# A change to a kernel

A Trainium2 kernel in raw Bass. Each change is traced through the code before it is run; then its result is given, and at the end why.

## The inputs

From the reference program:

~~~python
kernel_name = 'mk_vit_tower_d2_tok_img768_r4_0a89f5'
~~~

The reference program's inputs, by name, type and shape:

~~~text
x: float32 [8, 64, 112, 112]
L0_tok_W: float32 [192, 576]
L0_tok_b: float32 [192]
L0_attn_W_qkv: float32 [192, 576]
L0_attn_W_proj: float32 [192, 192]
L0_attn_b_proj: float32 [192]
L0_attn_temp: float32 [8, 1, 1]
L0_ffn_fc1_w: float32 [768, 192]
L0_ffn_fc1_b: float32 [768]
L0_ffn_fc2_w: float32 [192, 768]
L0_ffn_fc2_b: float32 [192]
L0_ffn_gate_pair: float32 [6, 2, 192]
L0_ffn_atom_in_w: float32 [5, 768, 192]
L0_ffn_atom_in_b: float32 [5, 768]
L0_ffn_atom_out_w: float32 [5, 192, 768]
L0_ffn_atom_out_b: float32 [5, 192]
L0_ffn_balance_bias: float32 [6, 2]
L1_attn_Wq: float32 [192, 192]
L1_attn_Wk: float32 [192, 192]
L1_attn_Wv: float32 [192, 192]
L1_attn_Wu: float32 [192, 192]
L1_attn_Wg: float32 [36, 192]
L1_attn_Wo: float32 [192, 192]
L1_attn_prior_mu: float32 [1, 1, 12, 16]
L1_attn_prior_log_tau: float32 [1, 1, 12, 1]
L1_ffn_ln_w: float32 [192]
L1_ffn_w_router: float32 [192, 16]
L1_ffn_wi: float32 [16, 192, 768]
L1_ffn_wo: float32 [16, 768, 192]
~~~

## The kernel

This version passes the check below. Parts that the changes do not touch are left out, as marked.

~~~python
from contextlib import ExitStack
import numpy as np
import concourse.bass as bass
from concourse import mybir
ALU = mybir.AluOpType
ACT = mybir.ActivationFunctionType
AX = mybir.AxisListType
F32 = mybir.dt.float32
U32 = mybir.dt.uint32
B, CIN, IMG = 8, 64, 112
D = 192
DH = D // 2
# ... lines 13 to 15 left out
NC = L // T
NQ = NC // 4
# ... lines 18 to 22 left out
HL, HD = 12, 16
# ... lines 24 to 30 left out
TPASS = 4
# ... lines 32 to 39 left out
GROUPS = {
# ... lines 41 to 44 left out
    "sums": "ug usum uprod sraw gates cum",
# ... lines 46 to 49 left out
def pack_plan():
    return [
# ... lines 52 to 57 left out
        ("ident", 128, 128), ("tri", T, T), ("ones", 128, 128), ("zeros", 128, ROW),
        ("reset", T, E * NC), ("cos", T, NC * HD // 2), ("sin", T, NC * HD // 2), ("pos", T, NC),
# ... lines 60 to 71 left out
        self.sem, self.names, self.at = sem, names.split(), 0
    def mark(self, instruction, name):
        assert self.names[self.at % len(self.names)] == name, (name, self.names, self.at)
        instruction.then_inc(self.sem, 1)
        self.at += 1
    def value(self, done, name):
        return done * len(self.names) + self.names.index(name) + 1
def build_tower(nc, xin, packed, out, rows, wi, wo_e, nb=B):
    where, total = pack_columns()
    ctx = ExitStack()
    with ctx:
# ... lines 83 to 93 left out
        def spread(ap, axis, n):
            ap = ap.unsqueeze(axis)
            shape = list(ap.shape)
            shape[axis] = n
            return ap.broadcast_to(shape)
# ... lines 99 to 102 left out
        ident, tri, ones, zeros = w("ident"), w("tri"), w("ones"), w("zeros")
        cos = w("cos").rearrange("p (c d) -> p c d", d=HD // 2)
        sin = w("sin").rearrange("p (c d) -> p c d", d=HD // 2)
        eps_ln, eps_rms = w("eps")[:, 0:1], w("eps")[:, 1:2]
        U = sb("U", [128, STAGE_COLUMNS])
# ... lines 108 to 171 left out
        gates = stage("gates", [T, NC, 2 * HL])
        es = sb("es", [T, 2 * HL, NC])
# ... lines 174 to 185 left out
        o3 = stage("o3", [T, 4, HL, 3, HD])
# ... lines 187 to 189 left out
        v3 = stage("v3", [T, 4, HL, 3, HD])
        qT = stage("qT", [128, 3, 3, T])
        kT = stage("kT", [128, 3, T])
        state = sb("state", [128, 2, 3, 4, 3 * HD])
# ... lines 194 to 196 left out
        osq = U[0:T, o3_at + 3 * HL * 3 * HD:o3_at + 3 * HL * 3 * HD + 2 * D].rearrange("p (c n) -> p c n", c=2)
# ... lines 198 to 228 left out
        S = {n: sem(n) for n in (
            "held packed_in atoms_in piece_in x_in0 x_in1 leads_given slots_kept "
            "conv_done conv_out xg_ready gram_read xh_ready turned xt_ready mix_done bias_in att_rsum h1_ready "
            "fc1_done gelu_done patches_done h2_ready ug_done ug_out gates_kept before_kept us_done uprod_done s_kept "
# ... lines 233 to 241 left out
        aB = Steps(sem("scalar_mix"), "norm exp")
# ... lines 243 to 245 left out
        dE = Steps(sem("vector_class"), "h xc prod sq sum pre nmax nrec log max min diff flag0 flag1 p1 p "
                                        "diag0 diag1 flags sel bias0 bias out0 out1 out2 out3 out4 out5 out6 out7 res")
        aE = Steps(sem("scalar_class"), "xcT hidT norm exp gelu")
# ... lines 249 to 252 left out
        dG = Steps(sem("vector_sums"), "max maxT diag shift scan0 scan1 excl sum eps einv al be0 be ga0 ga1 ga")
        pG = Steps(sem("tensor_sums"), "maxT max sums")
        aG = Steps(sem("scalar_sums"), "exp gates state0")
# ... lines 256 to 266 left out
        dR = Steps(sem("vector_route"), "scale max shift eq first lowest onehot psum prob prs keepp scan excl prio "
                                        "under keep pz pos posx")
        aR = Steps(sem("scalar_route"), "exp")
        pR = Steps(sem("tensor_route"), "sums")
        dS = Steps(sem("vector_setup"), "vsum vmean vmid pad state sel xcT slots gsq gss nmax nrec gate router tau taumu s0 s1 s2 invt")
# ... lines 272 to 284 left out
        def hold(eng):
            eng.sem_inc(S["held"], 1)
# ... lines 287 to 292 left out
        def _(sp):
# ... lines 294 to 297 left out
            sp.dma_start(rows[0:1, :], zeros[0:1, :]).then_inc(S["rows_written"], 16)
# ... lines 299 to 364 left out
        def _(pe):
# ... lines 366 to 369 left out
            def turn(q, p, first=0):
                pe.wait_ge(S["xt_ready"], 2 * q + p + 1)
                pe.wait_ge(S["xh_ready"], 2 * q + p + 1)
                for j in range(2):
                    for k in range(2):
                        t = tr(PS[0:DH, first + p, (2 * k + j) * T:(2 * k + j + 1) * T],
                               xh[:, 2 * p + j, k * DH:(k + 1) * DH], ident[0:T, 0:T])
                t.then_inc(S["turned"], 1)
# ... lines 378 to 383 left out
            def zero(bk, p, n):
                mm(bank(bk, p, n), zeros[0:T, 0:p], zeros[0:T, 0:n], start=True, stop=False, skip_group_check=True)
# ... lines 386 to 409 left out
            def zero_sums():
                for k in range(3):
                    mm(PS[:, 7, k * GRAM_AT:(k + 1) * GRAM_AT], zeros[0:T, 0:128], zeros[0:T, 0:GRAM_AT],
# ... lines 413 to 489 left out
            def front(b, after=None):
# ... lines 491 to 496 left out
                def stage_c(i, more):
                    q = b * (TPASS * NQ) + i
                    g = b * NQ + i
                    for p in range(2):
                        pe.wait_ge(S["xt_ready"], 2 * q + p + 3)
                        pe.wait_ge(S["h1_ready"], 2 * g + p + 1)
                        tile_pair(p, 6 + p, xT, mix, D).then_inc(S["mix_done"], 1)
                        if more:
                            turn(q + 1, p)
                for p in range(2):
                    turn(b * (TPASS * NQ), p)
# ... lines 508 to 554 left out
                def fc1_of(i, freed=lambda: None):
                    q = b * (TPASS * NQ) + NQ + i
                    g = b * NQ + i
                    pe.wait_ge(S["xt_ready"], 2 * q + 4)
# ... lines 559 to 572 left out
                def turn_next(i):
                    q = b * (TPASS * NQ) + NQ + i + 1
                    for p in range(2):
                        pe.wait_ge(S["xt_ready"], 2 * q + p + 1)
# ... lines 577 to 632 left out
                    route_sums(after)
                fc1_of(1, ordered)
                turn_next(1)
                class_turned()
                class_hidden()
                filled(0)
                fc2_of(1)
                class_back()
                fc1_of(2, hidden_read)
                turn_next(2)
                class_flags()
                filled(1)
                fc2_of(2)
                fc1_of(3, flags_read)
                turn_next(3)
                class_out(0)
                filled(2)
                fc2_of(3)
                fc1_of(4, first_half_read)
                turn_next(4)
                filled(3)
                fc2_of(4)
                fc1_of(5)
                turn_next(5)
                class_out(1)
                filled(4)
                fc2_of(5)
                fc1_of(NQ - 1, second_half_read)
                filled(NQ - 1)
                fc2_of(NQ - 1, lambda: [turn(b * (TPASS * NQ) + 2 * NQ, p) for p in range(2)])
                def stage_f(i, more):
                    q = b * (TPASS * NQ) + 2 * NQ + i
                    g = b * NQ + i
                    for p in range(2):
                        pe.wait_ge(S["xt_ready"], 2 * q + p + 3)
                        pe.wait_ge(S["ug_out"], 2 * g + p + 1)
                        tile_pair(p, 2 + p, xT, halves["wug"], GU).then_inc(S["ug_done"], 1)
                        if more:
                            turn(q + 1, p)
                    pe.wait_ge(S["uprod_done"], g + 1)
                    for c in range(4):
                        pe.wait_ge(S["ug_out"], 2 * g + c // 2 + 3)
                        mm(bank(4 + c, T, D), tri, ug[:, c, 0:D], start=True, stop=False)
                        pe.wait_ge(S["before_kept"], b + 4 * g + c + 1)
                        mm(bank(4 + c, T, D), ones[0:T, 0:T], usum[:, c, :], start=False, stop=True)\
                            .then_inc(S["us_done"], 1)
# ... lines 679 to 698 stand in the diff
                    g = b * NQ + i
                    pe.wait_ge(S["xt_ready"], 2 * q + c // 2 + 3)
                    if c == 0:
                        pe.wait_ge(S["xt_ready"], 2 * q + 4)
                    if c == 2:
                        pe.wait_ge(S["o_out"], 4 * g + 1)
                    for k in range(2):
                        m = mm(bank(2 + c, T, 2 * D), xT[:, k, c, :], halves["wqkv"][:, k, 0:2 * D],
                               start=k == 0, stop=k == 1)
                    m.then_inc(S["qk_done"], 1)
                    for k in range(2):
                        m = mm(PS[0:T, (6, 0)[c // 2], (c % 2) * D:(c % 2 + 1) * D], xT[:, k, c, :],
                               halves["wqkv"][:, k, 2 * D:3 * D], start=k == 0, stop=k == 1)
                    if c % 2 == 1:
                        m.then_inc(S["v_done"], 1)
                def turn_part(c, n, bk):
                    for k in range(3):
                        t = tr(PS[:, bk, k * T:(k + 1) * T],
                               qk[:, c, n * HL + 4 * k:n * HL + 4 * k + 4, :].rearrange("p h d -> p (h d)"),
                               ident[0:T, 0:T])
                    return t
                def turn_routed(n, p):
                    router_turn(b, n, p, 6, xh)
                def logits(n, x=xT):
                    router_logits(b, n, 6, x)
                def turn_keys(i, c):
                    g = b * NQ + i
                    pe.wait_ge(S["qk_ready"], 4 * g + c + 5)
                    if c == 0:
                        pe.wait_ge(S["v_out"], 2 * g + 1)
                    elif c == 1:
                        pe.wait_ge(S["kt_out"], 4 * g + 1)
                    else:
                        pe.wait_ge(S["qt_out"], 4 * g + c)
                    turn_part(c, 1, 6).then_inc(S["kt_done"], 1)
                def turn_queries(i, c, routed=False):
                    g = b * NQ + i
                    if c and routed:
                        pe.wait_ge(S["rt_xt"], 2 * (g - 2) + c - 1)
                        hold(pe)
                    elif c:
                        pe.wait_ge(S["kt_out"], 4 * g + c + 1)
                    turn_part(c, 0, 6 if c else 1).then_inc(S["qt_done"], 1)
                def turn_outputs(i, p, last=False):
                    g = b * NQ + i
                    pe.wait_ge(S["oln_ready"], 2 * g + p + 1)
# ... lines 745 to 767 left out
                            if c and k == 0:
                                pe.wait_ge(S["s_out"], 16 * g + 4 * (c - 1) + j + 1)
                            lanes = slice(32 * j, 32 * j + 32)
                            m = mm(PS[0:T, 2 + j, k * T:(k + 1) * T], kT[lanes, k, :], qT[lanes, c % 3, k, :],
                                   start=True, stop=True)
                            if k == 2:
                                m.then_inc(S["s_done"], 1)
                def new_state(i, c):
                    g = b * NQ + i
                    pe.wait_ge(S["v3_ready"], 4 * g + c + 5)
                    pe.wait_ge(S["st_out"], 4 * g + c + 1)
                    for k in range(3):
                        for j in range(4):
                            m = mm(PS[32 * j:32 * j + 32, 7, k * 3 * HD:(k + 1) * 3 * HD],
                                   qk[:, c, HL + 4 * k + j, :],
                                   v3[:, c, 4 * k + j, :, :].rearrange("p j d -> p (j d)"),
                                   start=False, stop=False, skip_group_check=True)
                    m.then_inc(S["st_done"], 1)
                def carried(i, c, last, routed=False):
                    g = b * NQ + i
                    pe.wait_ge(S["o_out"], 4 * g + c + 1)
                    if c == 0:
                        pe.wait_ge(S["h3_ready"], 2 * g + 2)
                    if more and not last:
                        conv_chunk(b + 1, i + 1, c, PS[0:T, 1, D:2 * D])
                    if routed and c < 2:
                        pe.wait_ge(S["kt_out"], 4 * g + c + 3)
                        turn_routed(i - 2, c)
                    elif routed and c == 2:
                        pe.wait_ge(S["qt_out"], 4 * g + 4)
                        logits(i - 2)
                    for k in range(3):
                        mm(PS[0:T, k // 2, (k % 2) * 12 * HD:(k % 2 + 1) * 12 * HD], qT[:, c % 3, k, :],
                           state[:, c % 2, k, :, :].rearrange("p j d -> p (j d)"),
                           start=k != 1, stop=False, skip_group_check=True)
                def gram_behind(i):
                    pe.wait_ge(S["st_out"], 4 * (b * NQ + i) + 4)
                    gram_of(b + 1, i)
                def outputs(i, c):
                    g = b * NQ + i
                    for j in range(4):
                        pe.wait_ge(S["s_out"], 16 * g + 4 * c + j + 1)
                        for k in range(3):
                            n = 4 * k + j
                            for at in range(0, T, 32):
                                to = min(at + 32, T)
                                m = mm(PS[at:to, n // 8, (n % 8) * 3 * HD:(n % 8 + 1) * 3 * HD],
# ... lines 815 to 825 stand in the diff
                    turn_keys(i, 0)
                    turn_queries(i, 0)
# ... lines 828 to 833 stand in the diff
                    turn_keys(i, 1)
                    if not first:
                        turn_outputs(i - 1, 1)
                    turn_queries(i, 1)
                    if not first:
                        project_outputs(i - 1, 1)
                    new_state(i, 0)
                    for c in range(1, 4):
                        scores(i, c)
                        if c < 3:
                            turn_keys(i, c + 1)
                        carried(i, c - 1, last, routed)
                        if c < 3:
                            turn_queries(i, c + 1, routed)
                        else:
                            if not last:
                                pe.wait_ge(S["qt_out"], 4 * (b * NQ + i) + 4)
                                if routed:
                                    pe.wait_ge(S["lg_out"], b * NQ + i)
                                turn_pair(i + 1, 0)
                            if more:
                                gram_behind(i)
                        outputs(i, c - 1)
                        if last and c == 3:
                            pe.wait_ge(S["v3_ready"], 4 * (b * NQ + i) + 8)
                            hold(pe)
                            pe.wait_ge(S["st_out"], 4 * (b * NQ + i) + 4)
                            pe.sem_inc(S["st_done"], 1)
                        else:
                            new_state(i, c)
                    if not last:
# ... lines 865 to 872 stand in the diff
                    stage_h(i, routed=True)
                stage_h(NQ - 1, last=True, routed=True)
                if more:
                    chain_mirror(b + 1)
                pe.wait_ge(S["lg_out"], b * NQ + NQ - 1)
                turn_routed(NQ - 2, 0)
                if more:
                    chain_products(b + 1)
                pe.wait_ge(S["rt_xt"], 2 * (b * NQ + NQ - 2) + 1)
                turn_routed(NQ - 2, 1)
                turn_outputs(NQ - 1, 0, last=True)
                logits(NQ - 2, xR)
                if more:
                    chain_logits(b + 1)
                project_outputs(NQ - 1, 0, last=True)
                turn_outputs(NQ - 1, 1, last=True)
                project_outputs(NQ - 1, 1, last=True)
                if more:
                    chain_projected(b + 1)
                    chain_mixing(b + 1)
            conv_stage()
            front(0)
            with pe.Fori(0, nb - 1) as b:
                back(b, more=True)
                front(b + 1, after=b)
            back(nb - 1, more=False)
            last_turned(nb - 1)
            last_logits(nb - 1)
            route_sums(nb - 1)
            with pe.Fori(0, NQ) as i:
                fill(nb - 1, i)
            def turn_rows(e):
                pe.wait_ge(S["moe_x"], e + 1)
                for n in range(4):
                    for k in range(2):
                        m = tr(PS[0:DH, n // 2, (2 * k + n % 2) * 128:(2 * k + n % 2 + 1) * 128],
                               mx[:, n, k * DH:(k + 1) * DH], ident)
                m.then_inc(S["moe_turned"], 1)
            def expert(e, k2, s, more=True):
                pe.wait_ge(S["moe_xt"], e + 1)
                pe.wait_ge(S[f"w1_in{s}"], 16 * k2 + 16)
                for f in range(FT):
                    if f == 4:
                        pe.wait_ge(S["moe_ra"], 3 * e + 1)
                    if f == 5:
                        pe.wait_ge(S["moe_rd"], 3 * e + 1)
# ... lines 919 to 942 left out
        def _(act):
            A = nc.scalar.activation
            act.wait_ge(S["packed_in"], 16)
            give_leads(act, xt_ready=2, ug_out=2, st_out=1, lg_out=1, x_kept=1, out_written=16)
# ... lines 947 to 949 left out
            aS.mark(A(tau[:, :], tau[:, :], ACT.Exp), "tau")
            act.wait_ge(dS.sem, dS.value(0, "invt"))
            def pair_out(q, p, bk):
                act.wait_ge(S["turned"], 2 * q + p + 3)
                A(xT[:, :, 2 * p:2 * p + 2, :], bank(bk, DH, 4 * T).rearrange("p (k c t) -> p k c t", k=2, c=2),
                  ACT.Copy).then_inc(S["xt_ready"], 1)
            def rows_out(q):
                for p in range(2):
                    act.wait_ge(S["turned"], 2 * q + p + 3)
                    A(xT_rows[:, 0, 2 * p:2 * p + 2, :], bank(p, 128, 2 * T).rearrange("p (c t) -> p c t", c=2), ACT.Copy)
                    for low in (0, D - 128):
                        m = A(xT_rows[low:low + D - 128, 1, 2 * p:2 * p + 2, :],
                              PS[0:D - 128, p, 2 * T:4 * T].rearrange("p (c t) -> p c t", c=2), ACT.Copy)
                    m.then_inc(S["xt_ready"], 1)
# ... lines 964 to 982 left out
            def router_rows(b, n, x):
                act.wait_ge(S["rt_xh"], 2 * (b * NQ + n) + 2)
                hold(act)
                A(ch(hx, n, 0, 4), x[:, :, :], ACT.Copy).then_inc(S["x_kept"], 1)
            def router_turned(b, n, p, bk, to):
                act.wait_ge(S["rt_turned"], 2 * (b * NQ + n) + p + 1)
                A(to[:, :, 2 * p:2 * p + 2, :], bank(bk, DH, 4 * T).rearrange("p (k c t) -> p k c t", k=2, c=2),
                  ACT.Copy).then_inc(S["rt_xt"], 1)
            def router_kept(b, n, bk):
                act.wait_ge(S["lg_done"], b * NQ + n + 1)
                hold(act)
                A(lg[:, :, bass.ds(4 * n, 4)].rearrange("p e c -> p c e"),
                  PS[0:T, bk, 4 * T:4 * T + 4 * E].rearrange("p (c e) -> p c e", c=4), ACT.Copy)\
# ... lines 996 to 1006 left out
            def chain_exp(b):
                act.wait_ge(dB.sem, dB.value(b, "rowm"))
                for n in range(2):
                    m = A(att0[:, n, :], att0[:, n, :], ACT.Exp, bias=rowm[:, n:n + 1])
                aB.mark(m, "exp")
            def route_exp(b):
                act.wait_ge(dR.sem, dR.value(b, "shift"))
                aR.mark(A(rtmp[:, :, :], rtmp[:, :, :], ACT.Exp), "exp")
            def front(b, after=None):
# ... lines 1016 to 1018 left out
                def first_normal(i, p):
                    q = b * (TPASS * NQ) + i
# ... lines 1021 to 1033 left out
                def mixed(i):
                    for p in range(2):
                        pair_out(b * (TPASS * NQ) + i, p, p)
# ... lines 1037 to 1043 left out
                xt_out(b * (TPASS * NQ) + NQ - 1)
# ... lines 1045 to 1048 left out
                rows_out(b * (TPASS * NQ) + NQ)
# ... lines 1050 to 1060 left out
                def turned_next(i):
                    rows_out(b * (TPASS * NQ) + NQ + i + 1)
# ... lines 1063 to 1067 left out
                if after is not None:
                    router_kept(after, NQ - 1, 4)
                turned_next(0)
                if after is not None:
                    route_exp(after)
                gelus(1)
                act.wait_ge(pE.sem, pE.value(b, "turned"))
                aE.mark(A(xcT[:, :, 0:NCLS], bank(5, DH, 2 * NCLS).rearrange("p (k n) -> p k n", k=2), ACT.Copy), "xcT")
                turned_next(1)
                if after is not None:
                    act.wait_ge(dR.sem, dR.value(after, "posx"))
                    hold(act)
                act.wait_ge(pE.sem, pE.value(b, "hidden"))
                A(chT[:, 0, :], bank(4, 128, 512), ACT.Copy)
                A(chT[0:96, 1, :], bank(5, 96, 512), ACT.Copy)
                aE.mark(A(chT[96:128, 1, 0:256], PS[96:128, 5, 0:256], ACT.Copy), "hidT")
                act.wait_ge(dE.sem, dE.value(b, "sum"))
                aE.mark(A(csum[:, 2:3], csum[:, 2:3], ACT.Sqrt), "norm")
                act.wait_ge(dE.sem, dE.value(b, "diff"))
                aE.mark(A(cext[:, 1:2], cext[:, 1:2], ACT.Exp), "exp")
                gelus(2)
                turned_next(2)
                act.wait_ge(dE.sem, dE.value(b, "pre"))
                aE.mark(A(chid[:, :, :, :].rearrange("p a k n -> p (a k n)"),
                          cpre[:, :, :].rearrange("p a n -> p (a n)"), ACT.Gelu), "gelu")
                with act.Fori(3, NQ - 1) as i:
                    gelus(i)
                    turned_next(i)
                gelus(NQ - 1)
                left(NQ - 1)
                act.wait_ge(dR3.sem, dR3.value(b, "agg"))
                act.wait_ge(dD.sem, dD.value(b * NQ + NQ - 2, "keep"))
                deviations(2, aR3, slice(0, NC - 4), "sd0")
                xt_out(b * (TPASS * NQ) + 2 * NQ)
                act.wait_ge(dD.sem, dD.value(b * NQ + NQ - 1, "keep"))
                deviations(2, aR3, slice(NC - 4, NC), "sd")
                def ug_to_sbuf(i, more):
                    g = b * NQ + i
                    act.wait_ge(S["uprod_done"], g + 1)
                    act.wait_ge(S["gates_kept"], g + 1)
                    act.wait_ge(S["us_done"], 4 * g + 4)
                    for p in range(2):
                        act.wait_ge(S["ug_done"], 2 * g + p + 1)
                        A(ug[:, 2 * p:2 * p + 2, :], bank(2 + p, T, 2 * GU).rearrange("p (c n) -> p c n", c=2),
                          ACT.Copy).then_inc(S["ug_out"], 1)
                    if more:
# ... lines 1114 to 1126 stand in the diff
                def x_out(n):
                    router_rows(b, n, xh)
                def routed_turned(n, p, to=xT):
                    router_turned(b, n, p, 6, to)
                def logits_kept(n):
                    router_kept(b, n, 6)
                def normal(i, behind=None):
                    q = b * (TPASS * NQ) + 3 * NQ + i
                    if behind is not None:
                        act.wait_ge(S["rt_turned"], 2 * (b * NQ + behind) + 2)
                        act.wait_ge(S["x_kept"], b * NQ + behind + 2)
                        hold(act)
                    for p in range(2):
                        act.wait_ge(S["turned"], 2 * q + p + 1)
                        hold(act)
                        for c in (2 * p, 2 * p + 1):
                            m = A(xh[:, c, :], one(ch(hx, i, c)), ACT.Identity, scale=ch(rs[2], i, c),
                                  bias=ch(nbias, i, c))
                        m.then_inc(S["xh_ready"], 1)
                def v_out(i, p):
                    g = b * NQ + i
                    act.wait_ge(S["v3_ready"], 4 * g + 4)
                    act.wait_ge(S["v_done"], 2 * g + p + 1)
                    A(vs[:, 2 * p:2 * p + 2, :], bank((6, 0)[p], T, 2 * D).rearrange("p (c n) -> p c n", c=2),
                      ACT.Copy).then_inc(S["v_out"], 1)
                def square(i, c):
                    g = b * NQ + i
                    act.wait_ge(S["qk_ready"], 4 * g + c + 5)
                    A(rope1[:, c, :, :], qk[:, c, :, 0:HD], ACT.Square).then_inc(S["squared"], 1)
                def roots(i, p):
                    act.wait_ge(dH.sem, dH.value(b * NQ + i, f"ss{p}"))
                    A(nrm[:, 2 * p:2 * p + 2, :], nrm[:, 2 * p:2 * p + 2, :], ACT.Sqrt).then_inc(S["rn_ready"], 1)
                def keys_turned(i, c):
                    act.wait_ge(S["kt_done"], 4 * (b * NQ + i) + c + 1)
                    A(kT[:, :, :], bank(6, 128, 3 * T).rearrange("p (k t) -> p k t", k=3), ACT.Copy)\
                        .then_inc(S["kt_out"], 1)
                def queries_turned(i, c):
                    act.wait_ge(S["qt_done"], 4 * (b * NQ + i) + c + 1)
                    A(qT[:, c % 3, :, :], bank(6 if c else 1, 128, 3 * T).rearrange("p (k t) -> p k t", k=3), ACT.Copy)\
                        .then_inc(S["qt_out"], 1)
                def state_out(i, c):
                    act.wait_ge(S["st_done"], 4 * (b * NQ + i) + c + 5)
                    for j in range(4):
                        lanes = slice(32 * j, 32 * j + 32)
                        m = A(state[lanes, (c + 1) % 2, :, j, :],
                              PS[lanes, 7, 0:9 * HD].rearrange("p (k d) -> p k d", k=3), ACT.Copy)
# ... lines 1173 to 1176 left out
                def deviation(i, p):
                    act.wait_ge(S["ovar"], 2 * (b * NQ + i) + p + 1)
                    A(ost[:, 2 * p:2 * p + 2, :], ost[:, 2 * p:2 * p + 2, :], ACT.Sqrt, bias=eps_ln[0:T],
                      scale=1.0 / HD).then_inc(S["osd_out"], 1)
                def outputs_turned(i, p, bk):
                    act.wait_ge(S["ot_done"], 2 * (b * NQ + i) + p + 1)
                    A(oT[:, :, 2 * p:2 * p + 2, :], bank(bk, DH, 4 * T).rearrange("p (k c t) -> p k c t", k=2, c=2),
                      ACT.Copy).then_inc(S["ot_out"], 1)
                def stage_h(i, first=False, last=False, routed=False):
# ... lines 1186 to 1195 left out
                    if not first:
                        outputs_turned(i - 1, 0, 1)
                    square(i, 3)
                    if not first:
                        deviation(i - 1, 1)
                    keys_turned(i, 1)
                    roots(i, 1)
                    if not first:
                        outputs_turned(i - 1, 1, 1)
                    queries_turned(i, 1)
                    state_out(i, 0)
                    if not last and not routed:
                        normal(i + 1)
                    keys_turned(i, 2)
                    if routed:
                        routed_turned(i - 2, 0)
                    queries_turned(i, 2)
                    if more:
                        conv_deviation(b + 1, i)
                    state_out(i, 1)
                    if routed:
                        x_out(i - 2)
                    keys_turned(i, 3)
                    if routed:
                        routed_turned(i - 2, 1)
                    queries_turned(i, 3)
                    if routed and not last:
                        normal(i + 1, behind=i - 2)
                    state_out(i, 2)
                    if routed:
                        logits_kept(i - 2)
                    if not last:
                        pair_out(b * (TPASS * NQ) + 3 * NQ + i + 1, 0, 6)
                    if last:
                        deviation_routed(i - 1)
                    square_outputs(i, 0)
                    deviation(i, 0)
                    if not first and not last:
                        deviation_routed(i - 1)
                    if last:
                        act.sem_inc(S["st_out"], 1)
                    else:
                        state_out(i, 3)
                    if not last:
                        pair_out(b * (TPASS * NQ) + 3 * NQ + i + 1, 1, 6)
                act.wait_ge(dR3.sem, dR3.value(b, "nbias"))
# ... lines 1242 to 1247 stand in the diff
                    stage_h(i, routed=True)
                stage_h(NQ - 1, last=True, routed=True)
                routed_turned(NQ - 2, 0, xR)
                x_out(NQ - 2)
                square_outputs(NQ - 1, 1)
                routed_turned(NQ - 2, 1, xR)
                deviation(NQ - 1, 1)
                outputs_turned(NQ - 1, 0, 1)
                logits_kept(NQ - 2)
                if more:
                    chain_norm(b + 1)
                outputs_turned(NQ - 1, 1, 1)
                if more:
                    chain_exp(b + 1)
            with act.Fori(0, NQ) as i:
                conv_deviation(0, i)
            front(0)
            with act.Fori(0, nb - 1) as b:
                back(b, more=True)
                front(b + 1, after=b)
            back(nb - 1, more=False)
            router_deviation(nb - 1, NQ - 1)
            last_turned(nb - 1)
            router_kept(nb - 1, NQ - 1, 4)
            last_root(nb - 1)
            route_exp(nb - 1)
            with act.Fori(0, NQ) as i:
                residual(nb - 1, i)
            def rows_turned(e):
                act.wait_ge(S["moe_turned"], e + 1)
                for p in range(2):
                    m = A(mT[:, :, 256 * p:256 * (p + 1)], bank(p, DH, 512).rearrange("p (k n) -> p k n", k=2),
                          ACT.Copy)
                m.then_inc(S["moe_xt"], 1)
            def hidden(e):
                act.wait_ge(S["moe_o"], 2 * e + 3)
                for f in (0, 2, 4):
                    act.wait_ge(S["moe_f"], 6 * e + f + 7)
                    A(mh[:, f, :], PS[:, 2 + f % 4, :], ACT.Relu).then_inc(S["moe_ra"], 1)
            rows_turned(0)
            with act.Fori(0, E - 1) as e:
                hidden(e)
                rows_turned(e + 1)
            hidden(E - 1)
        @block.vector
        def _(dve):
# ... lines 1294 to 1309 left out
            dS.mark(ts(v_mean, v_mean, -1.0 / HD, None, ALU.mult), "vmean")
            settle(dS, 0, "vmean")
            dS.mark(tt(v_heads, v_heads, spread(v_mean, 3, HD), ALU.add), "vmid")
            dS.mark(nc.vector.memset(qk[:, :, :, :], 0.0), "pad")
            dS.mark(nc.vector.memset(state[:, :, :, :, :], 0.0), "state")
# ... lines 1315 to 1327 left out
            dS.mark(tt(gate, gate, spread(gss[:, :], 2, D), ALU.mult), "gate")
            dS.mark(tt(halves["router"], halves["router"], spread(w("lnwT"), 2, EP), ALU.mult), "router")
            dS.mark(ts(tau[:, :], w("logtau"), -50.0, 30.0, ALU.max, ALU.min), "tau")
            dve.wait_ge(aS.sem, aS.value(0, "tau"))
            dS.mark(tt(taumu.rearrange("p (h d) -> p h d", h=HL), w("mu").rearrange("p (h d) -> p h d", h=HL),
                       spread(tau[:, :], 2, HD), ALU.mult), "taumu")
            dS.mark(tt(scoef[:, :, :], spread(w("pos"), 2, HL), spread(tau[:, :], 1, NC), ALU.add), "s0")
# ... lines 1335 to 1337 left out
            dS.mark(ts(scoef[:, :, :], scoef[:, :, :], -1.0 / HD ** 0.5, None, ALU.mult), "s2")
# ... lines 1339 to 1397 left out
            def conv_stage():
                with dve.Fori(0, NQ) as i:
                    for p in range(2):
                        dve.wait_ge(S["conv_done"], 2 * i + p + 3)
                        tt(ch(hc, i, 2 * p, 2), bank(4 + p, T, 2 * D).rearrange("p (c n) -> p c n", c=2),
                           spread(w("tok_b"), 1, 2), ALU.add).then_inc(S["conv_out"], 1)
# ... lines 1404 to 1432 left out
            def chain_softmax(b):
                dve.wait_ge(aB.sem, aB.value(b, "exp"))
# ... lines 1435 to 1438 left out
                dB.mark(tt(att0[:, :, :], att0[:, :, :], spread(rsum[:, :], 2, DH), ALU.mult), "att")
# ... lines 1440 to 1473 left out
            def route_choice(b):
                dve.wait_ge(S["lg_out"], NQ * b + NQ + 1)
                by_chunk = lg[:, :, :].rearrange("p e c -> p c e")
                dR.mark(tt(lg[:, :, :], lg[:, :, :], spread(rn[:, :], 1, E), ALU.mult), "scale")
# ... lines 1478 to 1480 left out
                dR.mark(tt(rtmp[:, :, :], lg[:, :, :], spread(rmax[:, :], 1, E), ALU.subtract), "shift")
                dR.mark(tt(prio[:, :, :], lg[:, :, :], spread(rmax[:, :], 1, E), ALU.is_equal), "eq")
                settle(dR, b, "eq")
                dR.mark(stt(prio[:, :, :], prio[:, :, :], -1000.0, spread(w("iota128")[:, 0:E], 2, NC), ALU.mult, ALU.add),
# ... lines 1485 to 1488 left out
                dR.mark(tt(onehot[:, :, :], prio[:, :, :], spread(posx[:, :], 1, E), ALU.is_equal), "onehot")
            def route_prob(b):
                dve.wait_ge(aR.sem, aR.value(b, "exp"))
# ... lines 1492 to 1519 left out
            def front(b, after=None):
# ... lines 1521 to 1538 left out
                def next_quad(i):
                    normalise(b * (TPASS * NQ) + NQ + i + 1, i + 1, 1, x=hc)
# ... lines 1541 to 1560 left out
                def patches(b, after):
                    def next_quad(i):
                        normalise(b * (TPASS * NQ) + NQ + i + 1, i + 1, 1, x=hc)
# ... lines 1564 to 1581 left out
                    dE.mark(tt(cprod[:, 0:2, :], gate, spread(xc[:, :], 1, 2), ALU.mult), "prod")
                    dE.mark(tt(cprod[:, 2, :], xc[:, :], xc[:, :], ALU.mult), "sq")
                    settle(dE, b, "sq")
                    dE.mark(red(csum[:, :], cprod[:, :, :], AX.X, ALU.add), "sum")
# ... lines 1586 to 1603 left out
                    tt(cpre[:, 0:24, :].rearrange("p (j t) n -> p j t n", j=3), back[:, 0:3, :, 0:NCLS],
                       spread(w("in_b")[:, 0:24].rearrange("p (j t) -> p j t", j=3), 3, NCLS), ALU.add)
                    dE.mark(tt(cpre[:, 24:30, :], back[:, 3, 0:6, 0:NCLS],
                               spread(w("in_b")[:, 24:30], 2, NCLS), ALU.add), "pre")
# ... lines 1608 to 1621 left out
                    dve.wait_ge(aE.sem, aE.value(b, "exp"))
# ... lines 1623 to 1670 left out
                    def second_normal():
# ... lines 1672 to 1674 left out
                        normalise(b * (TPASS * NQ) + 2 * NQ, 0, 2)
                    fed(NQ - 1, second_normal, lambda: normalise(b * (TPASS * NQ) + 2 * NQ + 1, 1, 2))
# ... lines 1677 to 1689 left out
                def s_of(i, prepare_next):
# ... lines 1691 to 1698 left out
                    tt(es[:, HL:2 * HL, bass.ds(4 * i, 4)].rearrange("p h c -> p c h"), sraw[:, :, :],
                       ch(scoef, i, 0, 4), ALU.mult).then_inc(S["s_kept"], 1)
                two_ahead(lambda i: normalise(b * (TPASS * NQ) + 2 * NQ + i, i, 2), s_of, first=2)
            def back(b, more):
                dve.wait_ge(S["s_kept"], 2 * NQ * b + 2 * NQ)
                dG.mark(red(smax[:, :], es[:, HL:2 * HL, :], AX.X, ALU.max), "max")
                dve.wait_ge(pG.sem, pG.value(b, "maxT"))
                dG.mark(red(smaxT[:, :], bank(2, HL, T), AX.X, ALU.max), "maxT")
                settle(dG, b, "maxT")
                dG.mark(ts(sdiag[:, :], ident[0:HL, 0:HL], smaxT[:, :], None, ALU.mult), "diag")
                dve.wait_ge(pG.sem, pG.value(b, "max"))
                dG.mark(tt(es[:, 0:HL, :], es[:, HL:2 * HL, :], spread(bank(3, T, HL), 2, NC), ALU.subtract), "shift")
                if more:
                    for p in range(2):
                        dve.wait_ge(S["conv_done"], 2 * NQ * (b + 1) + p + 3)
                        tt(hc[:, 2 * p:2 * p + 2, :], bank(p, T, 2 * D).rearrange("p (c n) -> p c n", c=2),
                           spread(w("tok_b"), 1, 2), ALU.add).then_inc(S["conv_out"], 1)
                dve.wait_ge(pG.sem, pG.value(b, "sums"))
                cumf = cum[:, :, :].rearrange("p (k h) c -> p k (h c)", k=2)
                for k in range(2):
                    dG.mark(nc.vector.tensor_tensor_scan(cumf[:, k, :], w("reset")[:, 0:HL * NC], bank(6 + k, T, HL * NC),
                                                         0.0, ALU.mult, ALU.add), f"scan{k}")
                settle(dG, b, "scan1")
                dG.mark(tt(cumf, cumf, PS[0:T, 6:8, 0:HL * NC], ALU.subtract), "excl")
                settle(dG, b, "excl")
                dG.mark(tt(cumf, cumf, PS[0:T, 4:6, 0:HL * NC], ALU.add), "sum")
                settle(dG, b, "sum")
                dve.wait_ge(aG.sem, aG.value(b, "gates"))
                gt = gates[:, :, :].rearrange("p c h -> p h c")
                sig1, sigh = gt[:, 0:HL, :], gt[:, HL:2 * HL, :]
                dG.mark(ts(cum[:, 0:HL, :], cum[:, 0:HL, :], 1e-12, None, ALU.add), "eps")
                settle(dG, b, "eps")
                dG.mark(nc.vector.reciprocal(cum[:, 0:HL, :], cum[:, 0:HL, :]), "einv")
                settle(dG, b, "einv")
                dG.mark(tt(coef[:, 0, :, :], cum[:, 0:HL, :], sigh, ALU.mult), "al")
                dG.mark(tt(coef[:, 1, :, :], sig1, sigh, ALU.subtract), "be0")
                settle(dG, b, "be0")
                dG.mark(tt(coef[:, 1, :, :], coef[:, 1, :, :], spread(invt[:, :], 1, HL), ALU.mult), "be")
                settle(dG, b, "be")
                dG.mark(tt(coef[:, 2, :, :], coef[:, 1, :, :], cum[:, HL:2 * HL, :], ALU.mult), "ga0")
                settle(dG, b, "ga0")
                dG.mark(tt(coef[:, 2, :, :], coef[:, 2, :, :], sigh, ALU.add), "ga1")
                settle(dG, b, "ga1")
                dG.mark(stt(coef[:, 2, :, :], coef[:, 2, :, :], -1.0, spread(invt[:, :], 1, HL), ALU.mult, ALU.mult),
                        "ga")
                def rope(i, c):
# ... lines 1745 to 1747 left out
                    x = bank(2 + c, T, 2 * D).rearrange("p (h d e) -> p h d e", d=HD // 2, e=2)
                    r1, r2 = (r[:, c, :, :].rearrange("p h (d e) -> p h d e", e=2) for r in (rope1, rope2))
                    tt(r1, x, spread(spread(one(ch(cos, i, c)), 1, 2 * HL), 3, 2), ALU.mult)
                    lo, hi = slice(0, HD // 4), slice(HD // 4, HD // 2)
                    for to, frm in ((lo, hi), (hi, lo)):
                        m = tt(r2[:, :, to], x[:, :, frm],
                               spread(spread(one(ch(sin, i, c)[:, :, to]), 1, 2 * HL), 3, 2), ALU.mult)
# ... lines 1755 to 1766 left out
                def masked(i, c):
# ... lines 1768 to 1770 left out
                    for j in range(4):
                        dve.wait_ge(S["s_done"], 16 * g + 4 * c + j + 1)
                        tt(att[:, c % 2, :, j, :], bank(2 + j, T, 3 * T).rearrange("p (k t) -> p k t", k=3),
                           spread(tri, 1, 3), ALU.mult).then_inc(S["s_out"], 1)
                def weigh(i, c, last):
# ... lines 1776 to 1779 left out
                    for n, heads_of in enumerate((slice(0, 8), slice(8, HL))):
                        k = heads_of.stop - heads_of.start
                        m = tt(o3[:, c, heads_of, :, :],
                               bank(n, T, k * 3 * HD).rearrange("p (h j d) -> p h j d", h=k, j=3),
                               spread(cq[:, c, heads_of, :], 3, HD), ALU.mult)
# ... lines 1785 to 1814 left out
                def stage_h(i, first=False, last=False, behind=False):
                    if behind:
                        dve.wait_ge(S["turned"], 2 * (b * (TPASS * NQ) + 3 * NQ + i) + 4)
# ... lines 1818 to 1950 left out
        def _(pool):
            tt, ts, cp = nc.gpsimd.tensor_tensor, nc.gpsimd.tensor_scalar, nc.gpsimd.tensor_copy
            pool.wait_ge(S["packed_in"], 16)
            give_leads(pool, gates_kept=1, v3_ready=4, qk_ready=4, slots_done=4)
            def add_bias(b, i, ready, name, x):
                pool.wait_ge(S["xh_ready"], ready)
                tt(ch(x, i, 0, 4), ch(x, i, 0, 4), spread(w(name), 1, 4), ALU.add).then_inc(S["bias_in"], 1)
            def scaled(b, i):
                for p in range(2):
                    pool.wait_ge(S["res_ready"], 2 * (b * NQ + i) + p + 1)
                    tt(xo[:, 2 * p:2 * p + 2, :], ch(hx, i, 2 * p, 2), spread(w("lnw")[0:T], 1, 2), ALU.mult)\
                        .then_inc(S["xo_ready"], 1)
            def image(b, after=None):
                with pool.Fori(0, NQ) as i:
                    add_bias(b, i, 2 * (b * (TPASS * NQ) + i) + 2, "bproj", hc)
# ... lines 1966 to 1970 left out
                with pool.Fori(0, NQ) as i:
                    if after is not None:
                        scaled(after, i)
                    add_bias(b, i, 2 * (b * (TPASS * NQ) + NQ + i) + 2, "fc2_b", hc)
# ... lines 1975 to 1980 left out
                with pool.Fori(0, NQ) as i:
# ... lines 1982 to 1989 left out
                    cp(ch(gates, i, 0, 4), ug[:, :, D:GU]).then_inc(S["gates_kept"], 1)
                def rotated(i, c):
# ... lines 1992 to 1994 left out
                    tt(qk[:, c, :, 0:HD], rope1[:, c, :, :], rope2[:, c, :, :], ALU.add).then_inc(S["qk_ready"], 1)
                def value_weights(i, p):
# ... lines 1997 to 2001 left out
                    lK.mark(tt(ck[:, pair, :, 0], es[:, 0:HL, at].rearrange("p h c -> p c h"), rk, ALU.mult), f"k0{p}")
                    lK.mark(tt(ck[:, pair, :, 1], es[:, HL:2 * HL, at].rearrange("p h c -> p c h"), rk, ALU.mult),
                            f"k1{p}")
                    lK.mark(cp(ck[:, pair, :, 2], rk), f"k2{p}")
                def weighted(i, p):
# ... lines 2007 to 2009 left out
                    for c in (2 * p, 2 * p + 1):
                        tt(v3[:, c, :, :, :], spread(vs[:, c, :].rearrange("p (h d) -> p h d", h=HL), 2, 3),
                           spread(ck[:, c, :, :], 3, HD), ALU.mult).then_inc(S["v3_ready"], 1)
# ... lines 2013 to 2033 left out
                def normal(i, p):
# ... lines 2035 to 2038 left out
                    tt(s, s, spread(mid, 3, HD), ALU.mult).then_inc(S["oln_ready"], 1)
# ... lines 2040 to 2105 left out
def _planes(x):
    n = x.shape[0]
    planes = np.zeros((n, 2, CIN, PLANES, OUTW + 1, OUTW), x.dtype)
# ... lines 2109 to 2122 left out
def _packed(a):
# ... lines 2124 to 2130 left out
    inv = (1.0 / 10000.0 ** (np.arange(0, HD, 2, dtype=np.float32) / np.float32(HD))).astype(np.float32)
    ang = np.arange(L, dtype=np.float32)[:, None] * inv[None, :]
    sign = np.where(np.arange(HD // 2) < HD // 4, -1.0, 1.0).astype(np.float32)
    def table(f, sg):
        t = f(ang).astype(np.float32) * sg
        return np.transpose(t.reshape(NC, T, HD // 2), (1, 0, 2)).reshape(T, -1)
# ... lines 2137 to 2142 left out
    eps = np.zeros((128, 2), np.float32)
    eps[:, 0], eps[:, 1] = 1e-5, 1e-6
    chunk = np.arange(NC, dtype=np.float32)
    parts = {
# ... lines 2147 to 2162 left out
        "ones": np.ones((128, 128), np.float32), "zeros": np.zeros((128, ROW), np.float32),
# ... lines 2164 to 2174 left out
    packed = np.zeros((128, total), np.float32)
# ... lines 2176 to 2199 left out
~~~

## The check

Each version is built for the chip and then run in the instruction-level simulator with its race detector on. The run must end, and the outputs must be finite and agree with the reference within bounds. A version can fail by a data race, a semaphore race, a deadlock, NaN or inf, wrong values, a read of memory that it has not written, or a refusal by the build. The simulator fills memory that was never written with NaN and refuses most reads of bytes that still belong to an earlier tile. The race detector takes semaphore waits and drains, with what follows from them, as order. Queue order serves between TensorE's matmuls and transposes, except in the row-tile case below; on another engine it does not order a compute instruction's write after an earlier compute instruction's read, whatever the distance. It also counts as data races, when nothing orders them, two engines on one PSUM bank and 32-partition quadrant, reads included; two matmuls from different row tiles of one tiling mode into one bank and quadrant; and two Pool instructions in which different Q7 cores both read or both write the same 16 partitions, the cores being counted from each operand's start partition. A wait on an engine's compute instruction covers its earlier compute instructions. Most reads of SBUF or PSUM bytes last written under another tensor's name are refused, padding included.

## Change 1, to the kernel above

~~~diff
--- before.py
+++ after.py
@@ -679,20 +679,28 @@
                 pipelined(pe, lambda: hold(pe),
                           lambda i: stage_f(i, True), lambda i: stage_f(i, False))
             def back(b, more):
+                def turn_pair(i, p):
+                    q = b * (TPASS * NQ) + 3 * NQ + i
+                    if p:
+                        pe.wait_ge(S["xt_ready"], 2 * q + 3)
+                    turn(q, p, first=6 - p)
                 if more:
                     conv_first(b + 1)
                 pe.wait_ge(dG.sem, dG.value(b, "max"))
                 pG.mark(tr(bank(2, HL, T), smax[:, :], ident[0:T, 0:T]), "maxT")
+                turn_pair(0, 0)
                 pe.wait_ge(dG.sem, dG.value(b, "diag"))
                 pG.mark(mm(bank(3, T, HL), ones[0:HL, 0:T], sdiag[:, :], start=True, stop=True), "max")
+                turn_pair(0, 1)
+                pe.wait_ge(S["xt_ready"], 2 * (b * (TPASS * NQ) + 3 * NQ) + 4)
+                hold(pe)
                 pe.wait_ge(aG.sem, aG.value(b, "exp"))
                 for k in range(2):
                     part = es[:, k * HL:(k + 1) * HL, :].rearrange("p h c -> p (h c)")
                     mm(bank(4 + k, T, HL * NC), tri, part, start=True, stop=True)
                     m = mm(bank(6 + k, T, HL * NC), ones[0:T, 0:T], part, start=True, stop=True)
                 pG.mark(m, "sums")
-                pe.wait_ge(aG.sem, aG.value(b, "state0"))
-                pe.wait_ge(dG.sem, dG.value(b, "ga"))
+                pe.wait_ge(dG.sem, dG.value(b, "sum"))
                 zero_sums()
                 def head(i, c):
                     q = b * (TPASS * NQ) + 3 * NQ + i
@@ -815,11 +823,6 @@
                                        att[:, c % 2, k, j, at:to], v3[:, c, n, :, :].rearrange("p j d -> p (j d)"),
                                        start=False, stop=True, skip_group_check=True)
                     m.then_inc(S["o_done"], 1)
-                def turn_pair(i, p):
-                    q = b * (TPASS * NQ) + 3 * NQ + i
-                    if p:
-                        pe.wait_ge(S["xt_ready"], 2 * q + 3)
-                    turn(q, p, first=6 - p)
                 def stage_h(i, first=False, last=False, routed=False):
                     for c in range(3):
                         head(i, c)
@@ -828,6 +831,9 @@
                     head(i, 3)
                     if not first:
                         turn_outputs(i - 1, 0)
+                    else:
+                        pe.wait_ge(aG.sem, aG.value(b, "state0"))
+                        hold(pe)
                     scores(i, 0)
                     if not first:
                         project_outputs(i - 1, 0)
@@ -865,8 +871,6 @@
                         turn_pair(i + 1, 1)
                     carried(i, 3, last)
                     outputs(i, 3)
-                for p in range(2):
-                    turn_pair(0, p)
                 stage_h(0, first=True)
                 stage_h(1)
                 with pe.Fori(2, NQ - 1) as i:
@@ -1114,13 +1118,6 @@
                         xt_out(b * (TPASS * NQ) + 2 * NQ + i + 1)
                 pipelined(act, lambda: hold(act),
                           lambda i: ug_to_sbuf(i, True), lambda i: ug_to_sbuf(i, False))
-                act.wait_ge(dG.sem, dG.value(b, "shift"))
-                aG.mark(A(es[:, 0:HL, :], es[:, 0:HL, :], ACT.Exp), "exp")
-                act.wait_ge(S["gates_kept"], NQ * b + NQ + 1)
-                aG.mark(A(gates[:, :, :], gates[:, :, :], ACT.Sigmoid), "gates")
-                aG.mark(A(state[:, 0, :, :, :], spread(zeros[:, 0:9 * HD].rearrange("p (k d) -> p k d", k=3), 2, 4),
-                          ACT.Copy),
-                        "state0")
             def back(b, more):
                 def deviation_routed(n):
                     router_deviation(b, n)
@@ -1242,6 +1239,15 @@
                 normal(0)
                 for p in range(2):
                     pair_out(b * (TPASS * NQ) + 3 * NQ, p, 6)
+                act.wait_ge(dG.sem, dG.value(b, "shift"))
+                aG.mark(A(es[:, 0:HL, :], es[:, 0:HL, :], ACT.Exp), "exp")
+                act.wait_ge(S["gates_kept"], NQ * b + NQ + 1)
+                aG.mark(A(gates[:, :, :], gates[:, :, :], ACT.Sigmoid), "gates")
+                aG.mark(A(state[:, 0, :, :, :], spread(zeros[:, 0:9 * HD].rearrange("p (k d) -> p k d", k=3), 2, 4),
+                          ACT.Copy),
+                        "state0")
+                act.wait_ge(dG.sem, dG.value(b, "ga"))
+                hold(act)
                 stage_h(0, first=True)
                 stage_h(1)
                 with act.Fori(2, NQ - 1) as i:
~~~

### Trace

1. Hunks in order.
   - PE `back`, top: `turn_pair` is defined earlier. `turn_pair(0, 0)` goes between `maxT` and `max`, and `turn_pair(0, 1)` after `max`. A wait on `xt_ready` 2q+4 plus `hold` precede the sums. The wait before `zero_sums` becomes dG "sum", replacing aG "state0" and dG "ga". Touched: banks 6 and 7, `xh`, `turned`.
   - PE: the old definition of `turn_pair` is removed, with the same body.
   - PE `stage_h`: the first trip waits for "state0" and holds before `scores(i, 0)`.
   - PE: the old loop over `turn_pair(0, p)` is removed.
   - ACT `front`, end: exp, gates and state0 are removed, with waits on "shift" and `gates_kept`.
   - ACT `back`: they return after `normal(0)` and both `pair_out`, followed by a wait on "ga" and a `hold`. Touched: `es`, `gates`, `state`.

2. Can the new order close a cycle? The queues for b = 0 are as follows, with NQ = 7 and q = 21.
   - DVE: max, [pG maxT], maxT, diag, [pG max], shift, conv adds, [pG sums], scans, excl, sum, [aG gates], eps to ga.
   - PE: [dG max], maxT, turn(21,0), [diag], max, turn(21,1), [xt_ready 46], [exp], sums, [sum], heads.
   - ACT: [nbias], normal(0), pair_out 0, pair_out 1, [shift], exp, gates, state0, [ga].
   - turn(21,0) needs `xt_ready` 43 and `xh_ready` 43. Quad 20 left `xt_ready` at 2+42 = 44. `xh_ready` 43 comes from `normal(0)`, which waits for `turned` 43 and 44.
   - `turned` carries a lead of 2, since `pair_out` waits for 2q+p+3 after turn(q,p). So 43 and 44 are the turns of quad 20, done in stage f.
   - pair_out 0 needs `turned` 45, and lifts `xt_ready` to 45. turn(21,1) waits for 2q+3 = 45. pair_out 1 lifts it to 46, which is 2q+4. Exp then needs "shift", and PE has already issued `max`.
   - ACT's wait on "ga" needs only sums and gates, both issued earlier. No cycle appears among these.

3. Does the "nbias" wait add one? DVE now cannot finish "shift" unless nbias is already done. The printed DVE `back` from "max" to "ga" holds no nbias mark, so it must stand either in the left-out part of DVE `front` or after "ga". The latter would hang. The line is left out. ACT takes `deviations` for dR3 in `front`, before stage f, which is consistent with the former but does not prove it.

4. Bank 6 at turn(21,0). Its last contents are stage f's `bank(4 + c, T, D)`, read by DVE before `s_kept`. DVE "max" waits for `s_kept` 2·NQ·b+2·NQ and PE waits for "max", so the reads are finished. Both pairs use bank 6, because `first=6 - p` plus p is 6, and `pair_out(..., p, 6)` reads the same bank. Pair 1 is written only after `xt_ready` 45. The sums write bank 6 only after 46. That is closed by `pe.wait_ge(S["xt_ready"], 2 * (b * (TPASS * NQ) + 3 * NQ) + 4)`.

5. Other banks in the overlap: DVE reads bank 2 (maxT), bank 3 (shift) and banks 0 and 1 (conv), while ACT reads bank 6. PE's `max` writes bank 3. DVE's banks and ACT's are distinct, and DVE reads banks 2 and 3 only after its waits on pG maxT and max, so none of the PSUM page's bank and quadrant collisions arises among these.

6. Is dG "sum" late enough for `zero_sums` and the heads? Scans and excl read 6 and 7, sum reads 4 and 5, shift reads 3, maxT reads 2 and conv reads 0 and 1. All are DVE instructions at or before "sum", and everything from eps to ga touches SBUF only. Heads write 2 to 5, 6 and 0, and `turn_queries` writes 1. Every bank is free by then.

7. The removed "ga" wait also ordered DVE against itself: ga → PE → `qk_done` → rope. Does rope, writing possibly staged `rope1`, now race with reads of `gates` and `cum`? These bytes can share `U`. The last reads of them are al, be0, ga0 and ga1. al and be0 are covered by `settle(dG, b, "be0")`. ga0 is settled before ga1. The ga step itself reads `coef` and `invt`, which are not in the "sums" group; the lines just before it in the listing show no wait after ga1.

8. Step 7's last clause needs checking. The printed sequence is `settle(dG, b, "ga1")`, then the "ga" mark. So ga1 is settled, and its read of `sigh` is complete before anything later on DVE. The suspicion about rope over `gates` falls there.

9. Who reads `coef` after "ga" without order? The computation of `cq` is left out. It needs norms that come from ACT `roots`, and ACT has passed `act.wait_ge(dG.sem, dG.value(b, "ga"))`. If Pool does it from a DVE result issued after ga, that wait covers ga as well.

10. ACT and Pool writes into `U`: `v_out` and `square` follow ACT's own wait on "ga", and this also orders ACT's sigmoid read of `gates` before them through DVE's wait on gates. Pool's `weighted` writes `v3` from `vs`, which ACT writes after "ga". Pool's `rotated` uses DVE rope output. Before ga, ACT writes only `xh`, `xT`, `es`, `gates` and `state`, and `xh` and `xT` are already live through the sums stage.

11. `normal(0)` used to run behind "shift". Is `xh` free, and is `xh_ready` single-valued? DVE makes the first 42 increments and ACT the next. ACT has already run `xt_out` for quad 20, which waits for `turned` 43 and 44. turn(20,1) waited for `xh_ready` 42, so all DVE increments precede ACT's 43rd. PE's reads of `xh` are finished by the same waits. `hx`, `rs[2]` and `nbias` are covered by the dR3 wait, and no printed line before ga writes them. For the last b the values only shift by 28 quads.

12. `xT` overwrite: the last reads are `tile_pair` in stage_f(NQ-1). The turns of quad 21 stand later on PE, and `pair_out` waits for their increments, which cover the earlier matmuls.

13. `state[:, 0]`: the first read is `carried(0, 0)`, after the new "state0" wait in `stage_h`. ACT marks state0 before its wait on "ga", so PE can pass. The old readers belong to batch b-1, before PE's `max`, and ACT still waits for "shift". `es` is written by exp after "shift" and read by the sums after "exp".

14. Step names keep their order: pG is maxT, max, sums, and aG is exp, gates, state0. The asserts in `mark` hold. No new operand form appears.

15. Weighing: the riskiest new access is the transpose pair placed in bank 6 between stage f's results and the sums, closed by the dG "max" wait and the `xt_ready` 2q+4 wait. The lost "ga" order is restored by ACT's own wait and by the settles. What remains is the unseen place of nbias. The forecast is a pass.

Verdict before the run: it passes the check (chance of passing: 86 in 100).

### Result

The version passed the check.

## Why change 1 passed

A near version failed with a data race:

~~~text
RaceCondition: Single-core race (core 0)
WRITE(U) without proper synchronization with prior op READ(U) which is DVE instruction #455, but this WRITE is only synchronized with DVE instructions through #448.
Prior Instruction I-10591 : DVE TensorTensor wait:S[vector_sums]>=R[DVE_tmp_10588] out=[dt.float32@coef_set+672:[[1008, 112], [1, 336]]] in=[dt.float32@coef_set+672:[[1008, 112], [1, 336]], dt.float32@U_set+5152:[[10624, 112], [1, 12], [24, 28]]] op=AluOpType.add  update:S[vector_sums]++1
[cut]
~~~

From that version to this one:

~~~diff
--- before.py
+++ after.py
@@ -1247,4 +1247,6 @@
                           ACT.Copy),
                         "state0")
+                act.wait_ge(dG.sem, dG.value(b, "ga"))
+                hold(act)
                 stage_h(0, first=True)
                 stage_h(1)
~~~

The easiest place to break is the reuse of `U`. PE used to wait for dG "ga" before `zero_sums` and the heads, so whatever followed from the heads stood behind DVE's coefficient work. Now PE waits only for `dG.value(b, "sum")`, which is late enough for the PSUM banks, since the printed steps from "eps" to "ga" use SBUF only. It does not order those steps' SBUF reads.

The line that keeps this right is `act.wait_ge(dG.sem, dG.value(b, "ga"))`, before ACT's `stage_h(0, first=True)`. A wait on an engine's compute instruction covers its earlier compute instructions, so ACT's later writes, and work that follows from them, come after every read of `gates` and `cum`.

The near version lacks exactly this wait and its `hold`. The reported read is an add with `coef` at +672 (2 × 336) as input and output, and a `U` operand of 12 by 28. That is "ga1", `coef[:, 2]` plus `sigh`. The writer is cut from the message. It is likely an ACT write of stage data such as `square` or `v_out`, or a Pool write; the layout of `U` is left out. The ordering rule comes from the check's text and the message.

On a chip. No chip run of this version is shown, and a pass in the simulator leaves that open.

The trace in hindsight. The forecast was right. Step 10 decided it, with step 7 raising the lost "ga" order. Step 7 is false in "show no wait after ga1": `settle(dG, b, "ga1")` stands before the "ga" mark, as step 8 corrects. Step 11 is false in "For the last b the values only shift by 28 quads": 28 is the shift per batch, and for b = 7 it is 196. Step 11's "DVE makes the first 42 increments" is not shown by the printed lines, and ACT's `first_normal(i, p)` in `front`, whose `q` covers the first seven quads of a batch, speaks against it. Step 3 (place of nbias) and step 9 (who computes `cq`) rested on left-out lines; the pass settles that nbias causes no hang and that no race arises there in the simulator.

To carry over. When a wait before matmuls is weakened to the last PSUM read, list the SBUF reads the old wait also covered, and check that each engine later writing that shared storage still has a wait reaching past them.
